# A change to a kernel

A Trainium2 kernel in raw Bass. Each change is traced through the code before it is run; then its result is given, and at the end why.

## The inputs

From the reference program:

~~~python
kernel_name = 'mk_decoder_postln_d1_seqx_r4_8a495b'
~~~

The reference program's inputs, by name, type and shape:

~~~text
x: float32 [4, 512, 256]
ctx_1024: float32 [4, 1601, 256]
L0_attn_in_proj_w: float32 [768, 256]
L0_attn_in_proj_b: float32 [768]
L0_attn_out_proj_w: float32 [256, 512]
L0_attn_out_proj_b: float32 [256]
L0_attn_dyn_w: float32 [240, 256]
L0_attn_dyn_b: float32 [240]
L0_xattn_w_q: float32 [256, 1024]
L0_xattn_w_kv: float32 [256, 2048]
L0_xattn_w_out: float32 [1024, 256]
L0_xattn_b_out: float32 [256]
L0_ffn_Wg: float32 [256, 8]
L0_ffn_W1: float32 [8, 256, 512]
L0_ffn_b1: float32 [8, 512]
L0_ffn_W2: float32 [8, 512, 256]
L0_ffn_b2: float32 [8, 256]
~~~

## The kernel

This version passes the check below. Parts that the changes do not touch are left out, as marked.

~~~python
from contextlib import ExitStack
import concourse.bass as bass
from concourse import mybir
P = 128
F32 = mybir.dt.float32
F32R = mybir.dt.float32r
U32 = mybir.dt.uint32
ALU = mybir.AluOpType
ACT = mybir.ActivationFunctionType
AX = mybir.AxisListType
B, N, E = 4, 512, 256
EC = E // P
NC = N // P
M = 1601
SH_, SD = 16, 16
TAPS, PAD_L = 15, 7
XH, XD = 16, 64
PAIRS = XH // 2
QUADS = XH // 4
MT = (M + P - 1) // P
M_LAST = M - (MT - 1) * P
CW = 402
KC0 = [0, CW, 2 * CW, M - CW]
NE, HID, TOPK = 8, 512, 2
# ... lines 25 to 30 left out
def sems(ctx, nc, names):
    return {n: ctx.enter_context(nc.semaphore(n)) for n in names.split()}
def need(eng, sem, value):
    if not isinstance(value, int) or value > 0:
        eng.wait_ge(sem, value)
def self_attention(nc, a, X, consts, loads, x1_hi, x1_lo):
    ident, ones, neghalf = consts["ident"], consts["ones"], consts["neghalf"]
    with ExitStack() as ctx:
        def sb(name, shape, dt=F32):
            return ctx.enter_context(nc.sbuf_tensor("sa_" + name, shape, dt))
# ... lines 41 to 71 left out
        st = sb("st", [P, B, 6])
# ... lines 73 to 89 left out
        def run(steps, order):
            for c in range(NC + 2):
                for name in order.split():
                    step, d = steps[name[0]]
# ... lines 94 to 99 left out
        def _(sp):
# ... lines 101 to 104 left out
            for c in range(NC):
# ... lines 106 to 110 left out
                if c == 0:
                    sp.dma_start(bias[:, 0:QKV], a["b_in"].broadcast_to([P, QKV])).then_inc(s["b_in"], 16)
                    sp.dma_start(bias[:, QKV:ALLW], a["b_dyn"].broadcast_to([P, DYN])).then_inc(s["b_in"], 16)
                    sp.dma_start(X[:], a["x"].rearrange("(t p) e -> p t e", p=P)).then_inc(s["res_in"], 16)
                    sp.dma_start(bo[:], a["b_o"].broadcast_to([P, E])).then_inc(s["res_in"], 16)
                    sp.dma_start(xbo[:], a["b_xo"].broadcast_to([P, E])).then_inc(s["res_in"], 16)
# ... lines 117 to 127 left out
        def _(pool):
# ... lines 129 to 138 left out
            def conv(c, t):
                w = tap[:, t, :, PAD_L - t:PAD_L - t + B].rearrange("p h i -> p i h")
                for i in range(B):
                    ins = nc.gpsimd.tensor_tensor(
                        cprod[:, i].rearrange("p (h d) -> p h d", d=SD),
                        qkv[:, c % 2, i, 2 * E:3 * E].rearrange("p (h d) -> p h d", d=SD),
                        w[:, i].unsqueeze(2).broadcast_to([P, SH_, SD]), ALU.mult)
# ... lines 146 to 150 left out
                need(pool, s["cat_tr"], B * (c - 1) + t + 1)
# ... lines 152 to 159 left out
            def add_output_bias(c):
                for t in range(B):
                    pool.wait_ge(s["x1_tr"], B * c + t + 1)
                    nc.gpsimd.tensor_tensor(X[:, t * NC + c], X[:, t * NC + c], xbo[:], ALU.add)
            split_x(0)
            split_x(1)
            for c in range(NC):
                logits = qkv[:, c % 2, :, QKV:ALLW].rearrange("p t (h k) -> p t h k", k=TAPS)
                pool.wait_ge(s["tap_max"], c + 1)
                for t in range(B):
                    ins = nc.gpsimd.tensor_tensor(tap[:, t], logits[:, t],
                                                  tmx[:, t].unsqueeze(2).broadcast_to([P, SH_, TAPS]), ALU.subtract)
                ins.then_inc(s["tap_sub"], 1)
                pool.wait_ge(s["tap_inv"], c + 1)
                for t in range(B):
                    ins = nc.gpsimd.tensor_tensor(tap[:, t], tap[:, t],
                                                  tden[:, t].unsqueeze(2).broadcast_to([P, SH_, TAPS]), ALU.mult)
# ... lines 177 to 190 left out
        def _(pe):
# ... lines 192 to 202 left out
            def project(c, t):
# ... lines 204 to 206 left out
                for h in range(2):
# ... lines 208 to 212 left out
                    for q, (xx, ww) in enumerate(((xT_hi, w_hi), (xT_lo, w_hi), (xT_hi, w_lo))):
# ... lines 214 to 238 left out
            def project_out(c, t):
# ... lines 240 to 244 left out
                need(pe, s["y_ready"], n)
                for q, (cc, ww) in enumerate(((cat_hi, wo_hi), (cat_lo, wo_hi), (cat_hi, wo_lo))):
# ... lines 247 to 250 left out
            def turn_x1(c, t):
                n = B * c + t
                pe.wait_ge(s["x1_done"], n + 1)
                need(pe, s["x1_lo_done"], n)
                for k in range(EC):
                    ins = nc.tensor.transpose(ps_x1[:, k * P:(k + 1) * P], X[:, t * NC + c, k * P:(k + 1) * P],
                                              ident[:])
                ins.then_inc(s["x1_tr"], 1)
            steps = dict(P=(project, 1), C=(turn_cat, -1), O=(project_out, -1), X=(turn_x1, -2))
            for t in range(B):
                project(0, t)
            run(steps, "C0 X0 C1 P0 X1 O0 C2 P1 P2 X2 O1 C3 X3 O2 O3 P3")
        @block.scalar
        def _(act):
# ... lines 265 to 269 left out
            def exp_taps(c):
                act.wait_ge(s["tap_sub"], c + 1)
                nc.scalar.activation(tap[:], tap[:], ACT.Exp).then_inc(s["tap_exp"], 1)
            def exp_scores(c):
                act.wait_ge(s["score_sub"], c + 1)
                nc.scalar.activation(sc[:], sc[:], ACT.Exp, scale=SD ** -0.5).then_inc(s["score_exp"], 1)
            def high_cat(c, t):
                n = B * c + t
                act.wait_ge(s["cat_tr"], n + 1)
                need(act, s["out_mm"], n - 1)
# ... lines 280 to 312 left out
            steps = dict(P=(take, 1), C=(high_cat, -1), X=(high_x1, -2), T=(exp_taps, 0), E=(exp_scores, 0), S=(split_x, 2))
            run(steps, "C0 X0 C1 X1 C2 T P0 X2 E P1 C3 S X3 P2 P3")
        @block.vector
        def _(dve):
# ... lines 317 to 335 left out
            for part, cols in enumerate((slice(0, QKV), slice(QKV, ALLW))):
# ... lines 337 to 339 left out
            low = slice(32, 64)
# ... lines 341 to 352 left out
            def tap_maxima(c):
                dve.wait_ge(s["qkv_ready"], 2 * B * (c + 1))
                logits = qkv[:, c % 2, :, QKV:ALLW].rearrange("p t (h k) -> p t h k", k=TAPS)
                nc.vector.tensor_reduce(tmx[:], logits, AX.X, ALU.max).then_inc(s["tap_max"], 1)
            def attend(c, part):
                q, k, v = (qkv[:, c % 2, :, j * E:(j + 1) * E] for j in range(3))
                if part == 0:
                    need(dve, s["attn_done"], c)
                    for t in range(B):
                        ins = nc.vector.tensor_tensor(prod[:, t].rearrange("p (i e) -> p i e", e=E), k,
                                                      q[:, t].unsqueeze(1).broadcast_to([P, B, E]), ALU.mult)
                    link(ins)
                elif part == 1:
                    link(nc.vector.tensor_reduce(sc[:].rearrange("p t i h -> p (t i h)"),
                                                 prod[:].rearrange("p t (g d) -> p (t g) d", d=SD), AX.X, ALU.add))
                    link(nc.vector.tensor_reduce(mx[:], sc[:].rearrange("p t i h -> p t h i"), AX.X, ALU.max))
                    nc.vector.tensor_tensor(sc[:], sc[:], mx[:].unsqueeze(2).broadcast_to([P, B, B, SH_]),
                                            ALU.subtract).then_inc(s["score_sub"], 1)
                elif part == 2:
                    dve.wait_ge(s["tap_exp"], c + 1)
                    link(nc.vector.tensor_reduce(tden[:], tap[:], AX.X, ALU.add))
                    nc.vector.reciprocal(tden[:], tden[:]).then_inc(s["tap_inv"], 1)
                elif part == 3:
                    dve.wait_ge(s["score_exp"], c + 1)
                    link(nc.vector.tensor_reduce(den[:], sc[:].rearrange("p t i h -> p t h i"), AX.X, ALU.add))
                    link(nc.vector.reciprocal(den[:], den[:]))
                    link(nc.vector.tensor_tensor(sc[:], sc[:], den[:].unsqueeze(2).broadcast_to([P, B, B, SH_]),
                                                 ALU.mult))
                elif part == 4:
                    for t in range(B):
                        ins = nc.vector.tensor_tensor(
                            prod[:, t].rearrange("p (i h d) -> p i h d", h=SH_, d=SD),
                            v.rearrange("p i (h d) -> p i h d", d=SD),
                            sc[:, t].unsqueeze(3).broadcast_to([P, B, SH_, SD]), ALU.mult)
                    link(ins)
                else:
                    link(nc.vector.tensor_tensor(prod[:, :, 0:2 * E], prod[:, :, 0:2 * E], prod[:, :, 2 * E:4 * E],
                                                 ALU.add))
                    need(dve, s["cat_tr"], B * c)
# ... lines 392 to 398 left out
            def residual(c, t):
# ... lines 400 to 402 left out
                elif t == 0:
                    dve.wait_ge(s["x1_done"], n)
                dve.wait_ge(s["out_mm"], n + 1)
                nc.vector.tensor_tensor(y[:, t], ps_out[:, 0:E], X[:, t * NC + c], ALU.add).then_inc(s["y_ready"], 1)
# ... lines 407 to 414 left out
            def normalise(c):
                dve.wait_ge(s["rstd_done"], c + 1)
                for t in range(B):
                    nc.vector.tensor_scalar(X[:, t * NC + c], y[:, t], mv[:, t, 0:1], rstd[:, t:t + 1],
# ... lines 419 to 422 left out
                if n >= 2:
                    dve.wait_ge(x1_out[n % 2], 32 * (n // 2))
                nc.vector.tensor_tensor(x1s_lo[:, n % 2], ps_x1[:, 0:E].rearrange("p (k n) -> p k n", k=EC),
                                        x1s_hi[:, n % 2].bitcast(F32), ALU.subtract).then_inc(s["x1_lo_done"], 1)
            steps = dict(W=(split_out, 0), A=(attend, 0), M=(tap_maxima, 1), C=(low_cat, -1), R=(residual, -1),
                         V=(statistics, -1), N=(normalise, -1), X=(low_x1, -2))
            tap_maxima(0)
            run(steps, "A0 X0 C0 C1 A1 A2 X1 R0 C2 A3 W X2 R1 C3 X3 R2 A4 R3 V A5 M N")
RING = 3
RING_JOBS = ("K", "Q", "MX", "SH", "V", "RS", "OP")
NPB = 7
MX_BEFORE = (0, 0, 0, 0, 1, 0, 0, 1, 0, 0, 1, 0, 1)
MX_BEHIND = (0, 1, 1, 1, 1, 1, 1, 1, 1, 1, 1, 1, 1)
def pexp_buffer(t):
    return NPB - 1 if t == MT - 1 else t % (NPB - 1)
def maxima_of(p):
    return [[("MX", p, c, h, q) for h in range(2)] for c in range(4) for q in range(NC)]
def first_keys(p):
    return [("K", p, 0), ("Q", p), ("K", p, 1)]
def first_round():
    steps = [("LDC",), ("LDA",), ("LDB",), ("X1",), ("WA",), ("CX", 0), ("CX", 1), ("WB",)] + first_keys(0)
    steps += [("K", 0, 2), ("K", 0, 3)]
    todo = maxima_of(0)
    for t in range(MT):
        for _ in range(2 if t < len(todo) - MT else 1):
            steps += todo.pop(0)
        steps.append(("V", t))
    for group in todo:
        steps += group
    return steps + [("SH", 0)] + first_keys(1)
def block(p, more, maxima, tail):
    steps = []
    def some(k):
        for _ in range(k):
            if maxima:
                steps.extend(maxima.pop(0))
# ... lines 459 to 464 stand in the diff
        if t % 2 == 1 and t >= 3:
            steps += [("PV", p, t - 3), ("PV", p, t - 2)]
        steps.extend(behind)
    some(len(maxima))
    steps += [("PV", p, t) for t in range(MT - 3, MT)]
    return steps + tail
def chain(p, back):
    return {3: ([("RS", p)], []), 4: ([], [("R1", p, 0)]), 5: ([], [("R1", p, 1)]), 6: ([], [("R1", p, 2)]),
            7: ([], [("R1", p, 3), ("R2", p)]), 8: ([], [("R3", p), ("R4", p)]),
            9: ([], [("OP", p, 0, back), ("OP", p, 1, back)])}
def join(*parts):
    out = {}
    for part in parts:
        for t, (before, behind) in part.items():
            b, e = out.get(t, ((), ()))
            out[t] = (list(b) + list(before), list(e) + list(behind))
    return out
def one_round(first=False, batch_ends=False, last=False):
    own = {1: ([], [("K", 1, 2), ("K", 1, 3)])}
    loads = {0: ([], ([] if last else [("LDB",)]) + [("LDA",)]), 10: ([], [("WA",)])}
    if batch_ends:
        loads = join(loads, {0: ([], [("LDC",)]), 2: ([], [("X1",)]), 5: ([], [("CX", 0)]), 8: ([], [("CX", 1)])})
    tail = [("SH", 1)] + ([] if last else first_keys(0))
    steps = block(0, join(own, loads, {} if first else chain(1, 1)), maxima_of(1), tail)
    if last:
        end = [("RS", 1)] + [("R1", 1, k) for k in range(4)] + [("R2", 1), ("R3", 1), ("R4", 1),
                                                               ("OP", 1, 0, 0), ("OP", 1, 1, 0)]
        return steps + block(1, chain(0, 0), [], end)
    nxt = {1: ([], [("K", 0, 2), ("K", 0, 3)]), 6: ([], [("WB",)])}
    values = {t: ([], [("V", t - 3), ("V", t - 2)]) for t in range(3, MT, 2)}
    tail = [("SH", 0)] + [("V", t) for t in range(MT - 3, MT)] + first_keys(1)
    return steps + block(1, join(nxt, values, chain(0, 0)), maxima_of(0), tail)
class Count:
    def __init__(self, before, steps, prev):
        self.before, self.here, self.prev, self.jobs, self.njobs = before, {}, prev, {}, 0
        self.prologue = not prev
        self.total = {}
        for st in steps:
            for k in self.keys(st, None):
                self.total[k] = self.total.get(k, 0) + 1
    def keys(self, st, _):
        out = [st[0]]
        if st[0] == "PV" and st[2] >= 1:
            out.append("ADD")
        if st[0] == "PV" and st[2] == MT - 1:
            out.append("COPY")
        if st[0] in RING_JOBS:
            out.append("ring%d" % (self.njobs % RING))
# ... lines 513 to 516 left out
    def of(self, key):
        return self.before.get(key, 0) + self.here.get(key, 0)
    def slot(self):
        return self.njobs % RING
    def job(self, st):
        if st in self.jobs:
            slot, n = self.jobs[st]
            return slot, self.before.get("ring%d" % slot, 0) + n
        slot, n = self.prev[st]
        return slot, self.before.get("ring%d" % slot, 0) + n
    def take(self, st):
        for k in self.keys(st, None):
            self.here[k] = self.here.get(k, 0) + 1
            if k.startswith("ring"):
                self.jobs[st] = (int(k[4:]), self.here[k])
    def left(self):
        return {st: (slot, n - self.total["ring%d" % slot]) for st, (slot, n) in self.jobs.items()}
def walk(eng, handle):
    def run(i, steps, before, prev):
        n = Count(before, steps, prev)
        n.start()
        for st in steps:
# ... lines 539 to 543 left out
    zero = run(0, one_round(first=True), opening.total, opening.left())
    left = zero.left()
    per_inner, per_ending = Count({}, inner, left).total, Count({}, ending, left).total
    def before(inners, endings):
        return {k: opening.total.get(k, 0) + zero.total.get(k, 0) + inners * per_inner.get(k, 0)
                + endings * per_ending.get(k, 0) for k in set(per_ending) | set(opening.total)}
    with eng.Fori(0, B - 1) as b:
        with eng.Fori(0, QUADS - 2) as j:
            run(QUADS * b + 1 + j, inner, before(3 * b + j, b), left)
        run(QUADS * b + 3, ending, before(3 * b + 2, b), left)
        run(QUADS * b + 4, inner, before(3 * b + 2, b + 1), left)
    with eng.Fori(0, QUADS - 2) as j:
        run(QUADS * (B - 1) + 1 + j, inner, before(3 * (B - 1) + j, B - 1), left)
    run(QUADS * B - 1, one_round(last=True), before(3 * B - 1, B - 1), left)
WA_W = EC * (P + P + 2 * P) + 2 * E
WB_W = EC * 2 * P
class FirstLoads:
    def __init__(self, nc, ctx):
        self.ctx_raw, self.wa_raw, self.wb_raw = (
            ctx.enter_context(nc.sbuf_tensor(n, shape, F32))
# ... lines 564 to 570 left out
def cross_attention(nc, a, X, consts, loads, x1_hi, x1_lo):
    ctx_raw, wa_raw, wb_raw = loads.ctx_raw, loads.wa_raw, loads.wb_raw
    ident, ones = consts["ident"], consts["ones"]
    with ExitStack() as ctx:
        def sb(name, shape, dt=F32):
            return ctx.enter_context(nc.sbuf_tensor("xa_" + name, shape, dt))
# ... lines 577 to 579 left out
        wb_hi, wb_lo = sb("wb_hi", [P, WB_W], F32R), sb("wb_lo", [P, WB_W], F32R)
        xh, xl = sb("xh", [P, EC, N], F32R), sb("xl", [P, EC, N], F32R)
        k_hi = [sb(f"k_hi{p}", [P, M], F32R) for p in range(2)]
        k_lo = [sb(f"k_lo{p}", [P, M], F32R) for p in range(2)]
        q_hi = [sb(f"q_hi{p}", [P, N], F32R) for p in range(2)]
        q_lo = [sb(f"q_lo{p}", [P, N], F32R) for p in range(2)]
        q_neg = [sb(f"q_neg{p}", [P, N], F32R) for p in range(2)]
        row_one = sb("row_one", [P, P], F32R)
        v = sb("v", [P, MT, 4 * XD])
        pexp = sb("pexp", [P, NPB, 2, N])
        total = [sb(f"total{p}", [P, 2, N]) for p in range(2)]
        parts = sb("parts", [P, 2, NC, 4])
        negmax = sb("negmax", [P, NC, P])
        pv_sb, sums, inv, att = (sb(x, [P, N]) for x in ("pv_sb", "sums", "inv", "att"))
        att_hi, att_lo = sb("att_hi", [P, N], F32R), sb("att_lo", [P, N], F32R)
        ps_s = ctx.enter_context(nc.psum_tensor("ps_s", [P, 2, 2, N], F32))
        ps_pv = ctx.enter_context(nc.psum_tensor("ps_pv", [P, N], F32))
        ps_ring = ctx.enter_context(nc.psum_tensor("ps_ring", [P, RING, 512], F32))
        s = sems(ctx, nc, "ones_set zero_set scores_ready exp_done pv_done add_done pv_copied att_ready "
                          "k_hi_done q_hi_done shift_ready x1_in ctx_hi_done ctx_lo_done "
                          "wa_hi_done wa_lo_done wb_hi_done wb_lo_done att_done att_hi_done filled0 filled1 filled2 "
                          "drained0 drained1 drained2 inv_ready")
        s.update(loads.sems)
        filled = [s[f"filled{r}"] for r in range(RING)]
        drained = [s[f"drained{r}"] for r in range(RING)]
        block = ctx.enter_context(nc.Block())
        def w_a(t, part, k):
            at = (k * P, EC * P + k * P, 2 * EC * P + k * 2 * P)[part]
            return t[:, at:at + (2 * P if part == 2 else P)]
        def w_b(t, part, k):
            return t[:, part * EC * P + k * P:part * EC * P + (k + 1) * P]
        def w_kq(hi, p, part, k):
            return w_a(wa_hi if hi else wa_lo, part, k) if p == 0 else w_b(wb_hi if hi else wb_lo, part, k)
        def w_out(t, p):
            at = EC * 4 * P + p * E
            return t[:, at:at + E]
        def rows(t):
# ... lines 617 to 622 stand in the diff
            return m // MT * (MT - 1) + max(m % MT, 1)
        def next_batch(i):
            return (i + 1) // QUADS
        def pack_at(i):
            return i % QUADS
        @block.sync
        def _(sp):
            def handle(i, n, st):
                kind = st[0]
                if n.prologue and kind in ("LDC", "LDA", "LDB"):
                    return
                if kind == "LDC":
                    need(sp, s["ctx_lo_done"], n.of("CX"))
                    sp.dma_start(ctx_raw[:], a["ctxT"][bass.ds(next_batch(i), 1)]
                                 .rearrange("b (k p) m -> p (b k) m", p=P)).then_inc(s["ctx_in"], 16)
                elif kind == "LDA":
                    need(sp, s["wa_lo_done"], n.of("WA"))
                    sp.dma_start(wa_raw[:], a["pack_a"][bass.ds(pack_at(i), 1)].rearrange("b p w -> p (b w)"))\
                        .then_inc(s["wa_in"], 16)
                elif kind == "LDB":
                    need(sp, s["wb_lo_done"], n.of("WB"))
                    sp.dma_start(wb_raw[:], a["pack_b"][bass.ds(pack_at(i), 1)].rearrange("b p w -> p (b w)"))\
                        .then_inc(s["wb_in"], 16)
                elif kind == "X1":
                    if not n.prologue:
                        slot, c = n.job(("K", 1, 3))
                        sp.wait_ge(filled[slot], c)
                    for dst, src in ((xh, x1_hi), (xl, x1_lo)):
                        sp.dma_start(dst[:].bitcast(F32), src[bass.ds(next_batch(i), 1)]
                                     .rearrange("b p k n -> p (b k) n")).then_inc(s["x1_in"], 16)
            walk(sp, handle)
        @block.tensor
        def _(pe):
            def take_bank(n):
                r = n.slot()
                need(pe, drained[r], n.of("ring%d" % r))
                return r
            def project(out, terms):
                for q, (w, x) in enumerate(terms):
                    ins = nc.tensor.matmul(out, w, x, start=q == 0, stop=q == len(terms) - 1)
                return ins
            def handle(i, n, st):
# ... lines 665 to 681 stand in the diff
                        need(pe, s["pv_copied"], n.of("COPY"))
                        if p == 0:
                            r, c = n.job(("V", MT - 1))
                            pe.wait_ge(drained[r], c)
                    pe.wait_ge(s["exp_done"], n.of("PV") + 1)
                    m, buf = rows(t), pexp_buffer(t)
                    for h in range(2):
                        at = (2 * p + h) * XD
                        ins = nc.tensor.matmul(ps_pv[half(h), :], v[0:m, t, at:at + XD], pexp[0:m, buf, h, :],
                                               start=t == 0, stop=t == MT - 1)
                    ins.then_inc(s["pv_done"], 1)
                elif kind == "K":
                    p, c = st[1:]
                    r = take_bank(n)
                    if c == 0:
                        if p == 0:
                            pe.wait_ge(s["ctx_lo_done"], n.of("CX"))
                            pe.wait_ge(s["wa_lo_done"], n.of("WA"))
                        else:
                            pe.wait_ge(s["wb_lo_done"], n.of("WB"))
                    cols = slice(KC0[c], KC0[c] + CW)
                    terms = [(w_kq(wh, p, 0, k), (ctx_hi if ch else ctx_lo)[:, k, cols])
                             for wh, ch in ((1, 1), (0, 1), (1, 0)) for k in range(EC)]
                    project(ps_ring[:, r, 0:CW], terms).then_inc(filled[r], 1)
                elif kind == "Q":
                    p = st[1]
                    r = take_bank(n)
                    pe.wait_ge(s["x1_in"], 32 * n.of("X1"))
                    terms = [(w_kq(wh, p, 1, k), (xh if ch else xl)[:, k, :])
                             for wh, ch in ((1, 1), (0, 1), (1, 0)) for k in range(EC)]
                    project(ps_ring[:, r, :], terms).then_inc(filled[r], 1)
                elif kind == "MX":
                    p, c, h, q = st[1:]
                    r = take_bank(n)
                    kr, kc = n.job(("K", p, c))
                    pe.wait_ge(drained[kr], kc)
                    if c == 0:
                        qr, qc = n.job(("Q", p))
                        pe.wait_ge(drained[qr], qc)
                    nc.tensor.matmul(ps_ring[:, r, 0:CW], q_hi[p][half(h), q * P:(q + 1) * P],
                                     k_hi[p][half(h), KC0[c]:KC0[c] + CW], start=True, stop=True)\
                        .then_inc(filled[r], 1)
                elif kind == "SH":
                    r = take_bank(n)
                    pe.wait_ge(s["shift_ready"], 2 * (n.of("SH") + 1))
                    for q in range(NC):
                        ins = nc.tensor.matmul(ps_ring[:, r, q * P:(q + 1) * P], negmax[:, q, :], ident[:],
                                               start=True, stop=True)
                    ins.then_inc(filled[r], 1)
                elif kind == "V":
                    t = st[1]
                    r = take_bank(n)
                    m, ms = rows(t), slice(t * P, t * P + rows(t))
                    terms = [((ctx_hi if ch else ctx_lo)[:, k, ms], w_a(wa_hi if wh else wa_lo, 2, k))
                             for wh, ch in ((1, 1), (0, 1), (1, 0)) for k in range(EC)]
                    project(ps_ring[0:m, r, 0:4 * XD], terms).then_inc(filled[r], 1)
                elif kind == "RS":
                    p = st[1]
                    r = take_bank(n)
                    pe.wait_ge(s["add_done"], n.of("ADD"))
                    for h in range(2):
                        ins = nc.tensor.matmul(ps_ring[half(h), r, :], ones[:, 0:XD], total[p][:, h, :],
                                               start=True, stop=True)
                    ins.then_inc(filled[r], 1)
                elif kind == "OP":
                    p, j = st[1:3]
                    r = take_bank(n)
                    pe.wait_ge(s["att_ready"], n.of("R4"))
                    for q in range(2):
                        cs = slice((2 * j + q) * P, (2 * j + q + 1) * P)
                        terms = [(att_hi[:, cs], w_out(wa_hi, p)), (att_lo[:, cs], w_out(wa_hi, p)),
# ... lines 753 to 775 stand in the diff
                    nc.scalar.copy(pv_sb[:], ps_pv[:]).then_inc(s["pv_copied"], 1)
                elif kind == "K":
                    p, c = st[1:]
                    r = n.slot()
                    act.wait_ge(filled[r], n.of("ring%d" % r) + 1)
                    skip = 3 * CW - KC0[3] if c == 3 else 0
                    nc.scalar.copy(k_hi[p][:, KC0[c] + skip:KC0[c] + CW], ps_ring[:, r, skip:CW])\
                        .then_inc(s["k_hi_done"], 1)
                elif kind == "Q":
                    p = st[1]
                    r = n.slot()
                    act.wait_ge(filled[r], n.of("ring%d" % r) + 1)
                    nc.scalar.copy(q_hi[p][:], ps_ring[:, r, :]).then_inc(s["q_hi_done"], 1)
                elif kind == "RS":
                    r = n.slot()
                    act.wait_ge(filled[r], n.of("ring%d" % r) + 1)
                    need(act, s["inv_ready"], n.of("R1"))
                    nc.scalar.copy(sums[:], ps_ring[:, r, :]).then_inc(drained[r], 1)
                elif kind == "R3":
                    act.wait_ge(s["att_done"], n.of("R3") + 1)
                    nc.scalar.copy(att_hi[:], att[:]).then_inc(s["att_hi_done"], 1)
                elif kind == "SH":
                    p = st[1]
                    r = n.slot()
                    act.wait_ge(filled[r], n.of("ring%d" % r) + 1)
                    nc.scalar.copy(q_neg[p][:], ps_ring[:, r, :]).then_inc(drained[r], 1)
                elif kind == "V":
                    t = st[1]
                    r = n.slot()
                    act.wait_ge(filled[r], n.of("ring%d" % r) + 1)
                    nc.scalar.copy(v[0:rows(t), t, :], ps_ring[0:rows(t), r, 0:4 * XD]).then_inc(drained[r], 1)
                elif kind == "CX":
                    k = st[1]
                    act.wait_ge(s["ctx_in"], 16 * n.of("LDC"))
                    if k == 0 and not n.prologue:
                        r, c = n.job(("K", 1, 3))
                        act.wait_ge(filled[r], c)
                    nc.scalar.copy(ctx_hi[:, k], ctx_raw[:, k]).then_inc(s["ctx_hi_done"], 1)
                elif kind == "WA":
                    act.wait_ge(s["wa_in"], 16 * n.of("LDA"))
                    nc.scalar.copy(wa_hi[:], wa_raw[:]).then_inc(s["wa_hi_done"], 1)
                elif kind == "WB":
                    act.wait_ge(s["wb_in"], 16 * n.of("LDB"))
                    nc.scalar.copy(wb_hi[:], wb_raw[:]).then_inc(s["wb_hi_done"], 1)
            walk(act, handle)
        def add(pool, n, st):
            p, t = st[1:]
            m, buf, b0 = rows(t), pexp_buffer(t), pexp_buffer(0)
            pool.wait_ge(s["exp_done"], n.of("PV") + 1)
            need(pool, s["add_done"], n.of("ADD"))
            first = pexp[0:m, b0] if t == 1 else total[p][0:m]
            nc.gpsimd.tensor_tensor(total[p][0:m], first, pexp[0:m, buf], ALU.add).then_inc(s["add_done"], 1)
        @block.gpsimd
        def _(pool):
            def handle(i, n, st):
                kind = st[0]
                if kind == "PV" and st[2] >= 1:
                    add(pool, n, st)
                elif kind == "CX" and st[1] == 0:
                    k = st[1]
                    pool.wait_ge(s["ctx_hi_done"], n.of("CX") + 1)
                    nc.gpsimd.tensor_tensor(ctx_lo[:, k], ctx_raw[:, k], ctx_hi[:, k].bitcast(F32), ALU.subtract)\
                        .then_inc(s["ctx_lo_done"], 1)
                elif kind == "WA":
                    pool.wait_ge(s["wa_hi_done"], n.of("WA") + 1)
                    nc.gpsimd.tensor_tensor(wa_lo[:], wa_raw[:], wa_hi[:].bitcast(F32), ALU.subtract)\
                        .then_inc(s["wa_lo_done"], 1)
                elif kind == "WB":
                    pool.wait_ge(s["wb_hi_done"], n.of("WB") + 1)
                    nc.gpsimd.tensor_tensor(wb_lo[:], wb_raw[:], wb_hi[:].bitcast(F32), ALU.subtract)\
                        .then_inc(s["wb_lo_done"], 1)
            walk(pool, handle)
        @block.vector
        def _(dve):
# ... lines 850 to 858 stand in the diff
                if kind == "CX" and st[1] == 1:
                    dve.wait_ge(s["ctx_hi_done"], n.of("CX") + 1)
                    nc.vector.tensor_tensor(ctx_lo[:, 1], ctx_raw[:, 1], ctx_hi[:, 1].bitcast(F32), ALU.subtract)\
                        .then_inc(s["ctx_lo_done"], 1)
                elif kind == "K":
                    p, c = st[1:]
                    r = n.slot()
                    skip = 3 * CW - KC0[3] if c == 3 else 0
                    cols = slice(KC0[c] + skip, KC0[c] + CW)
                    dve.wait_ge(s["k_hi_done"], n.of("K") + 1)
                    nc.vector.tensor_tensor(k_lo[p][:, cols], ps_ring[:, r, skip:CW],
                                            k_hi[p][:, cols].bitcast(F32), ALU.subtract).then_inc(drained[r], 1)
                elif kind == "Q":
                    p = st[1]
                    r = n.slot()
                    dve.wait_ge(s["q_hi_done"], n.of("Q") + 1)
                    nc.vector.tensor_tensor(q_lo[p][:], ps_ring[:, r, :], q_hi[p][:].bitcast(F32), ALU.subtract)\
                        .then_inc(drained[r], 1)
                elif kind == "MX":
                    p, c, h, q = st[1:]
                    r = n.slot()
                    dve.wait_ge(filled[r], n.of("ring%d" % r) + 1)
                    nc.vector.tensor_reduce(parts[:, h, q, c:c + 1], ps_ring[:, r, 0:CW], AX.X, ALU.max)\
                        .then_inc(drained[r], 1)
                elif kind == "SH":
# ... lines 884 to 891 stand in the diff
                        r, c = n.job(("RS", st[1]))
                        dve.wait_ge(drained[r], c)
                        need(dve, s["att_done"], n.of("R2"))
                    cs = slice(st[2] * N // 4, (st[2] + 1) * N // 4)
                    nc.vector.reciprocal(inv[:, cs], sums[:, cs]).then_inc(s["inv_ready"], 1)
                elif kind == "R2":
                    dve.wait_ge(s["inv_ready"], n.of("R1"))
                    dve.wait_ge(s["pv_copied"], n.of("R2") + 1)
                    need(dve, s["att_ready"], n.of("R4"))
                    nc.vector.tensor_tensor(att[:], pv_sb[:], inv[:], ALU.mult).then_inc(s["att_done"], 1)
                elif kind == "R4":
                    dve.wait_ge(s["att_hi_done"], n.of("R4") + 1)
                    nc.vector.tensor_tensor(att_lo[:], att[:], att_hi[:].bitcast(F32), ALU.subtract)\
                        .then_inc(s["att_ready"], 1)
                elif kind == "OP":
                    p, j, back = st[1:]
                    r = n.slot()
                    dve.wait_ge(filled[r], n.of("ring%d" % r) + 1)
                    xs = X[:, bass.ds((i - back) // QUADS * NC + 2 * j, 2), :].rearrange("p t e -> p (t e)")
                    nc.vector.tensor_tensor(xs, ps_ring[:, r, :], xs, ALU.add).then_inc(drained[r], 1)
            walk(dve, handle)
ASG = TOPK * B * NC
NBK = B * N * TOPK // P + NE - 1
YROWS = TOPK * B * N + NBK * P
def experts(nc, a, X, consts, out):
    ident, ones, neghalf = consts["ident"], consts["ones"], consts["neghalf"]
    T = B * NC
    BF16 = mybir.dt.bfloat16
    x2 = nc.dram_tensor("x2", [B * N, E], F32, kind="Internal").ap()
    ybuf = nc.dram_tensor("ybuf", [YROWS, E], F32, kind="Internal").ap()
    with ExitStack() as ctx:
        def sb(name, shape, dt=F32):
            return ctx.enter_context(nc.sbuf_tensor("ex_" + name, shape, dt))
        WW = EC * HID + HC * E
        w_hi = sb("w_hi", [P, NE, WW], F32R)
        w_lo = sb("w_lo", [P, NE, WW], F32R)
# ... lines 928 to 933 left out
        st_, mv, rstd = sb("st", [P, T, 6]), sb("mv", [P, T, 2]), sb("rstd", [P, T])
# ... lines 935 to 958 left out
        col = sb("col", [P, 1])
# ... lines 960 to 978 left out
        s = sems(ctx, nc, "const_in w_in0 w_in1 w_hi_done w_lo_done var_ready rstd_half rstd_ready x_done x2_out xT_tr "
                          "xT_done gate_mm gate_sub gate_exp zero_set b1_tr b_hi_done b_ready consts_done mask_ready rank_mm "
# ... lines 981 to 990 left out
        def tiles(b):
            return slice(NC * b, NC * (b + 1))
        @block.sync
        def _(sp):
# ... lines 995 to 998 left out
            for b in range(B):
                sp.wait_ge(s["x_done"], NC * (b + 1))
                sp.dma_start(x2.rearrange("(t p) e -> p t e", p=P)[:, tiles(b), :], X[:, tiles(b), :])\
# ... lines 1002 to 1011 left out
            for b in range(B):
                sp.wait_ge(s["fdone"], NC * (b + 1))
                sp.dma_start(out[b].rearrange("(t p) e -> p t e", p=P), X[:, tiles(b), :]).then_inc(s["stored"], 16)
            sp.wait_ge(s["stored"], 16 * B)
        @block.gpsimd
        def _(pool):
# ... lines 1018 to 1020 left out
            nc.gpsimd.iota(col[:], pattern=[[0, 1]], base=1, channel_multiplier=1, allow_small_or_imprecise_dtypes=True)
# ... lines 1022 to 1071 left out
        def _(pe):
# ... lines 1073 to 1079 left out
            for t in range(T):
                pe.wait_ge(s["x_done"], t + 1)
                need(pe, s["xT_done"], t - 1)
                for k in range(EC):
                    ins = nc.tensor.transpose(ps_x[:, t % 2, k * P:(k + 1) * P], X[:, t, k * P:(k + 1) * P], ident[:])
# ... lines 1085 to 1106 left out
            def turn_x(q):
                pe.wait_ge(g_in[q % 3], 16 * (q // 3 + 1))
                need(pe, s["xb_done"], q - 1)
# ... lines 1110 to 1113 left out
            def first_layer(q):
# ... lines 1115 to 1117 left out
                need(pe, s["h_copied"], q - 1)
                terms = [(x, w, k) for x, w in ((xb_hi, w_hi), (xb_lo, w_hi), (xb_hi, w_lo)) for k in range(EC)]
                for n, (x, w, k) in enumerate(terms):
# ... lines 1121 to 1126 left out
            def turn_h(q):
                pe.wait_ge(s["h_copied"], q + 1)
                need(pe, s["h_done"], q - 1)
# ... lines 1130 to 1132 left out
            def second_layer(q):
                e = experts_of[q]
                pe.wait_ge(s["h_done"], q + 1)
                need(pe, s["y_copied"], q - 1)
                nc.tensor.matmul(ps_y[:, q % 2, 0:E], sel[:, q % 2], bx[:, HID:HID + E], start=True, stop=False)
                terms = [(h, w, c) for h, w in ((h_hi, w_hi), (h_hi, w_lo), (h_lo, w_hi)) for c in range(HC)]
                for n, (h, w, c) in enumerate(terms):
                    at = EC * HID + c * E
                    ins = nc.tensor.matmul(ps_y[:, q % 2, 0:E], h[:, q % 2, c * P:(c + 1) * P],
                                           w[:, bass.ds(e, 1), at:at + E].rearrange("p a n -> p (a n)"),
# ... lines 1143 to 1157 left out
        def _(act):
            act.wait_ge(s["zero_set"], 1)
            nc.scalar.copy(bx[:], zero[:, 0:1].broadcast_to([P, HID + E]))
# ... lines 1161 to 1167 left out
            for t in range(T):
                act.wait_ge(s["xT_tr"], t + 1)
                need(act, s["gate_mm"], t - 1)
                nc.scalar.copy(xT_f[:, t % 2].rearrange("p k n -> p (k n)"), ps_x[:, t % 2, 0:E]).then_inc(s["xT_done"], 1)
            act.wait_ge(s["gate_sub"], 1)
            nc.scalar.activation(probs[:], probs[:], ACT.Exp).then_inc(s["gate_exp"], 1)
# ... lines 1174 to 1178 left out
            def take_x(q):
                act.wait_ge(s["xb_tr"], q + 1)
                need(act, s["h_mm"], q - 1)
                nc.scalar.copy(xb_hi[:, q % 2], ps_x[:, q % 2, 0:E]).then_inc(s["xb_hi_done"], 1)
                need(act, s["y_mm"], q - 1)
                nc.scalar.copy(sel[:, q % 2], pick[:, q:q + 1].bitcast(F32).broadcast_to([P, P])).then_inc(s["sel_done"], 1)
            def take_h(q):
                act.wait_ge(s["h_mm"], q + 1)
                need(act, s["h_tr"], q - 1)
                nc.scalar.copy(h_f[:, q % 2], ps_h[:, q % 2]).then_inc(s["h_copied"], 1)
            def high_h(q):
                act.wait_ge(s["h_tr"], q + 1)
                need(act, s["y_mm"], q - 1)
# ... lines 1192 to 1200 left out
        def _(dve):
# ... lines 1202 to 1206 left out
            nc.vector.memset(zero[:], 0.0).then_inc(s["zero_set"], 1)
            def statistics(t0, sem):
                for t in range(t0, t0 + NC):
                    ins = nc.vector.bn_stats(st_[:, t], X[:, t])
# ... lines 1211 to 1214 left out
            def normalise(t0, sem):
                for t in range(t0, t0 + NC):
                    nc.vector.tensor_scalar(X[:, t], X[:, t], mv[:, t, 0:1], rstd[:, t:t + 1],
                                            ALU.subtract, ALU.mult).then_inc(sem, 1)
            def over_experts(x):
                return x.unsqueeze(2).broadcast_to([P, T, NE])
# ... lines 1221 to 1227 left out
            link(nc.vector.tensor_reduce(gred[:], logits, AX.X, ALU.max))
            nc.vector.tensor_tensor(probs[:], logits, over_experts(gred[:]), ALU.subtract).then_inc(s["gate_sub"], 1)
            dve.wait_ge(s["gate_exp"], 1)
            link(nc.vector.tensor_reduce(gred[:], probs[:], AX.X, ALU.add))
# ... lines 1232 to 1243 left out
            for j in range(TOPK):
                ins = nc.vector.tensor_tensor(hot[:, j], iota[:, 0:NE].unsqueeze(1).broadcast_to([P, T, NE]),
# ... lines 1246 to 1250 left out
            nc.vector.tensor_tensor(norm[:], top[:, :, 0:TOPK], gred[:].unsqueeze(2).broadcast_to([P, T, TOPK]), ALU.mult)
# ... lines 1252 to 1259 left out
            link(nc.vector.tensor_tensor(steps16[:], count[:].unsqueeze(2).broadcast_to([P, NE, T]), steps16[:], ALU.is_gt))
            link(nc.vector.tensor_reduce(blocks[:], steps16[:], AX.X, ALU.add))
# ... lines 1262 to 1266 left out
            link(nc.vector.tensor_tensor(run[:], run[:], before_e[:].unsqueeze(2).broadcast_to([P, NE, T]), ALU.add))
# ... lines 1268 to 1273 left out
            link(nc.vector.tensor_reduce(pos[:], picked[:].rearrange("p j t e -> p (j t) e"), AX.X, ALU.add))
# ... lines 1275 to 1279 left out
            link(nc.vector.tensor_tensor(one_q[:], iota[:, 0:NBK].unsqueeze(1).broadcast_to([P, ASG, NBK]),
                                         quo[:].unsqueeze(2).broadcast_to([P, ASG, NBK]), ALU.is_equal))
            nc.vector.tensor_scalar(val_q[:, :, 0], one_q[:], col[:], None, ALU.mult).then_inc(s["val_done"], 1)
            nc.vector.tensor_tensor(val_q[:, :, 1], one_q[:], iota_a[:].unsqueeze(2).broadcast_to([P, ASG, NBK]), ALU.mult)\
                .then_inc(s["val_done"], 1)
            for n in range(0, ASG, 8):
                nc.vector.tensor_tensor(one_r[:, n:n + 8], iota[:].unsqueeze(1).broadcast_to([P, 8, P]),
                                        rem[:, n:n + 8].unsqueeze(2).broadcast_to([P, 8, P]), ALU.is_equal)\
                    .then_inc(s["one_r_done"], 1)
            link(nc.vector.tensor_tensor(past[:], ends[:].unsqueeze(1).broadcast_to([P, NBK, NE]),
                                         iota[:, 0:NBK].unsqueeze(2).broadcast_to([P, NBK, NE]), ALU.is_le))
            link(nc.vector.tensor_reduce(eid[:], past[:], AX.X, ALU.add))
            link(nc.vector.tensor_scalar(eid[:], eid[:], float(NE - 1), None, ALU.min))
            nc.vector.tensor_copy(eidi[:], eid[:])
            nc.vector.tensor_tensor(pick[:], eid[:], row_of[:].broadcast_to([P, NBK]), ALU.is_equal)
# ... lines 1295 to 1311 left out
            def take_x(q):
                dve.wait_ge(s["xb_hi_done"], q + 1)
                need(dve, s["h_mm"], q - 1)
                nc.vector.tensor_tensor(xb_lo[:, q % 2], ps_x[:, q % 2, 0:E], xb_hi[:, q % 2].bitcast(F32), ALU.subtract)\
                    .then_inc(s["xb_done"], 1)
            def low_h(q):
                dve.wait_ge(s["h_hi_done"], q + 1)
                need(dve, s["y_mm"], q - 1)
# ... lines 1320 to 1335 left out
            for b in range(B):
                for t in range(NC * b, NC * (b + 1)):
                    dve.wait_ge(s["first_added"], t + 1)
                    link(nc.vector.scalar_tensor_tensor(out=X[:, t], in0=back[:, T + t], scalar=norm[:, t, 1:2], in1=X[:, t],
                                                        op0=ALU.mult, op1=ALU.add))
                    ins = nc.vector.tensor_tensor(X[:, t], X[:, t], back[:, t], ALU.add)
# ... lines 1342 to 1348 left out
def build(nc, a, out):
    with ExitStack() as ctx:
        X = ctx.enter_context(nc.sbuf_tensor("X", [P, B * NC, E], F32))
# ... lines 1352 to 1354 left out
        with ExitStack() as early:
            loads = FirstLoads(nc, early)
            self_attention(nc, a, X, consts, loads, x1_hi, x1_lo)
            cross_attention(nc, a, X, consts, loads, x1_hi, x1_lo)
        experts(nc, a, X, consts, out)
def layout(i):
    import numpy as np
    f = {k: np.asarray(v) for k, v in i.items()}
    q, k = f["L0_xattn_w_q"], f["L0_xattn_w_kv"][:, :XH * XD]
    v, o = f["L0_xattn_w_kv"][:, XH * XD:], f["L0_xattn_w_out"]
    def cols(w, quad, pair=None):
        lo = quad * 4 * XD if pair is None else (quad * 2 + pair) * 2 * XD
        w = w[:, lo:lo + (4 if pair is None else 2) * XD]
        return w.reshape(EC, P, -1).transpose(1, 0, 2).reshape(P, -1)
    def rows(quad, pair):
        return o[(quad * 2 + pair) * P:(quad * 2 + pair + 1) * P]
    nxt = [(j + 1) % QUADS for j in range(QUADS)]
    pack_a = np.stack([np.concatenate([cols(k, n, 0), cols(q, n, 0), cols(v, n), rows(j, 0), rows(j, 1)], 1)
                       for j, n in enumerate(nxt)])
# ... lines 1374 to 1402 left out
~~~

## The check

Each version is built for the chip and then run in the instruction-level simulator with its race detector on. The run must end, and the outputs must be finite and agree with the reference within bounds. A version can fail by a data race, a semaphore race, a deadlock, NaN or inf, wrong values, a read of memory that it has not written, or a refusal by the build. The simulator fills memory that was never written with NaN and refuses most reads of bytes that still belong to an earlier tile.

## Change 1, to the kernel above

~~~diff
--- before.py
+++ after.py
@@ -459,6 +459,8 @@
     for t in range(MT):
         some(MX_BEFORE[t])
         steps.append(("S", p, t))
+        if t % 2 == 1 or t == MT - 1:
+            steps.append(("SX", p, t - t % 2))
         some(MX_BEHIND[t])
         before, behind = more.get(t, ((), ()))
         steps.extend(before)
@@ -617,6 +619,10 @@
             return M_LAST if t == MT - 1 else P
         def half(p64):
             return slice(0, XD) if p64 == 0 else slice(XD, P)
+        def buf_of(p, t):
+            return (p * MT + t) % 2
+        def shifted_with(t):
+            return (t,) if t == MT - 1 else (t, t + 1)
         def user_before(p, t):
             return p * MT + t - (MT if t == MT - 1 else NPB if t < NPB - 1 else NPB - 1)
         def adds_through(m):
@@ -665,17 +671,24 @@
                 kind = st[0]
                 if kind == "S":
                     p, t = st[1:]
+                    need(pe, s["exp_done"], n.of("S") - 1)
+                    m, ms = rows(t), slice(t * P, t * P + rows(t))
+                    for q, (kk, qq) in enumerate(((k_hi[p][:, ms], q_hi[p]), (k_lo[p][:, ms], q_hi[p]),
+                                                  (k_hi[p][:, ms], q_lo[p]))):
+                        for h in range(2):
+                            nc.tensor.matmul(ps_s[0:m, buf_of(p, t), h, :], kk[half(h)], qq[half(h), :],
+                                             start=q == 0, stop=False)
+                elif kind == "SX":
+                    p, t = st[1:]
                     if t == 0:
                         r, c = n.job(("SH", p))
                         pe.wait_ge(drained[r], c)
-                    need(pe, s["exp_done"], n.of("S") - 1)
-                    m, ms = rows(t), slice(t * P, t * P + rows(t))
-                    for q, (kk, qq) in enumerate(((k_hi[p][:, ms], q_hi[p]), (k_lo[p][:, ms], q_hi[p]),
-                                                  (k_hi[p][:, ms], q_lo[p]), (row_one[:, 0:m], q_neg[p]))):
-                        for h in range(2):
-                            ins = nc.tensor.matmul(ps_s[0:m, t_of(n), h, :], kk[half(h)], qq[half(h), :],
-                                                   start=q == 0, stop=q == 3)
-                    ins.then_inc(s["scores_ready"], 1)
+                    both = shifted_with(t)
+                    for g, (u, h) in enumerate((u, h) for u in both for h in range(2)):
+                        at, m = slice(32 * g, 32 * g + 32), rows(u)
+                        ins = nc.tensor.matmul(ps_s[0:m, buf_of(p, u), h, :], row_one[at, 0:m], q_neg[p][at, :],
+                                               start=False, stop=True)
+                    ins.then_inc(s["scores_ready"], len(both))
                 elif kind == "PV":
                     p, t = st[1:]
                     if t == 0:
@@ -753,23 +766,22 @@
                                  (att_hi[:, cs], w_out(wa_lo, p))]
                         ins = project(ps_ring[:, r, q * E:(q + 1) * E], terms)
                     ins.then_inc(filled[r], 1)
-            def t_of(n):
-                return n.here.get("S", 0) % 2
             pe.wait_ge(s["ones_set"], 1)
             walk(pe, handle)
         @block.scalar
         def _(act):
             def handle(i, n, st):
                 kind = st[0]
-                if kind == "S":
-                    p, t = st[1:]
-                    act.wait_ge(s["scores_ready"], n.of("S") + 1)
-                    m, buf, prev = rows(t), pexp_buffer(t), user_before(p, t)
+                if kind == "SX":
+                    p = st[1]
+                    act.wait_ge(s["scores_ready"], n.of("S"))
                     first = n.before.get("S", 0)
-                    need(act, s["pv_done"], first + prev + 1)
-                    need(act, s["add_done"], n.before.get("ADD", 0) + adds_through(prev))
-                    nc.scalar.activation(pexp[0:m, buf], ps_s[0:m, (p * MT + t) % 2], ACT.Exp, scale=XD ** -0.5)\
-                        .then_inc(s["exp_done"], 1)
+                    for t in shifted_with(st[2]):
+                        m, buf, prev = rows(t), pexp_buffer(t), user_before(p, t)
+                        need(act, s["pv_done"], first + prev + 1)
+                        need(act, s["add_done"], n.before.get("ADD", 0) + adds_through(prev))
+                        nc.scalar.activation(pexp[0:m, buf], ps_s[0:m, buf_of(p, t)], ACT.Exp, scale=XD ** -0.5)\
+                            .then_inc(s["exp_done"], 1)
                 elif kind == "PV" and st[2] == MT - 1:
                     act.wait_ge(s["pv_done"], n.of("PV") + 1)
                     need(act, s["att_done"], n.of("R2"))
@@ -850,9 +862,9 @@
             nc.vector.memset(negmax[:], 0.0)
             nc.vector.memset(att[:], 0.0).then_inc(s["zero_set"], 1)
             dve.wait_ge(s["zero_set"], 1)
-            for h in range(2):
-                nc.vector.memset(att[h * XD:h * XD + 1, 0:P], 1.0).then_inc(s["zero_set"], 1)
-            dve.wait_ge(s["zero_set"], 3)
+            for g in range(4):
+                nc.vector.memset(att[32 * g:32 * g + 1, 0:P], 1.0).then_inc(s["zero_set"], 1)
+            dve.wait_ge(s["zero_set"], 5)
             nc.vector.tensor_copy(row_one[:], att[:, 0:P]).then_inc(s["ones_set"], 1)
             def handle(i, n, st):
                 kind = st[0]
@@ -884,8 +896,9 @@
                     p = st[1]
                     r, c = n.job(("MX", p, 3, 1, NC - 1))
                     dve.wait_ge(drained[r], c)
-                    for h, col in ((0, 0), (1, XD)):
-                        nc.vector.tensor_reduce(negmax[:, :, col:col + 1], parts[:, h], AX.X, ALU.max, negate=True)\
+                    for h in range(2):
+                        nc.vector.tensor_reduce(negmax[:, :, 32 * h::XD].rearrange("p q g -> p g q"),
+                                                parts[:, h].unsqueeze(1).broadcast_to([P, 2, NC, 4]), AX.X, ALU.max, negate=True)\
                             .then_inc(s["shift_ready"], 1)
                 elif kind == "R1":
                     if st[2] == 0:
~~~

### Trace

1. Hunks in order.
 - `block`: a new step `("SX", p, t - t % 2)` follows `S` at odd t and at t = 12.
 - Helpers: `buf_of` and `shifted_with`.
 - PE: `S` keeps three product terms into `ps_s`. `SX` adds the shift from 32-row slices of `row_one` and `q_neg`, and increments `scores_ready` by `len(both)`. The `drained` wait on the SH job moves to `SX`.
 - ACT: the `S` handler becomes `SX`, with one or two exps behind one wait.
 - DVE setup: four memsets, and `zero_set` reaches 5.
 - DVE `SH`: each reduce writes two columns of `negmax`.

2. Tile counts. MT = 13 and M_LAST = 65. A block gives S0, S1, SX0, S2, S3, SX2, ..., S10, S11, SX10, S12, SX12. `shifted_with(12)` is `(12,)`, the others give pairs, so `scores_ready` gains 13 per block. ACT waits for `n.of("S")`: 2 at the first SX, 8 at SX6, 13 at SX12. The numbers agree.

3. Is a `ps_s` buffer overwritten early? `need(pe, s["exp_done"], n.of("S") - 1)`: S2 needs 1, S3 needs 2, S12 needs 11, and S of block 1, t = 0 (global 13, buffer 1) needs 12. Each value is the exp of the tile two back, which used the same buffer. The awaited exp always belongs to an earlier SX, so no cycle arises.

4. Shift layout. `negmax[:, :, 32 * h::XD]` names columns 0, 64 for head 0 and 32, 96 for head 1. The SH matmul turns columns into rows, so `q_neg` rows 0, 32, 64, 96 hold h0, h1, h0, h1. In SX, g = 0..3 is (t,0), (t,1), (t+1,0), (t+1,1), which matches. `row_one` is one at rows 32g and zero elsewhere. The reduce input is `[P, 2, NC, 4]` with a zero step and its output `[P, 2, NC]`, so the shapes agree. Values are right.

5. Setup. The `att` memset raises `zero_set` to 1, four more to 5, and `dve.wait_ge(s["zero_set"], 5)` precedes the copy. Starts 0, 32, 64, 96 are quadrant starts.

6. With the SH wait moved, what protects `k_lo` and `q_lo` for S0? PE itself waited at every MX on `drained[kr]` and, for c = 0, on `drained[qr]`. All maxima of p precede the SH of p in the tail. `q_neg` is first read in SX0, behind the moved wait. Closed.

7. `pexp` reuse. Exp 7 needs PV1, emitted at t = 3; exps 10 and 11 need PV4 and PV5, emitted at t = 7, before SX10. Exp 12 uses buffer 6, last read by the previous block's PV12. Adds follow the same steps. No deadlock.

8. Row tiles. For t = 12, S's last matmul on rows 64..127 writes bank (b, 1), and SX's g = 1 on rows 32..63 writes the same bank with no wait between. The Trainium skill's PSUM page says two TensorE writes from different row tiles of one tiling mode into one bank × quadrant can collide. The original kept `half(h)` rows with bank h. For pairs, g = 2 likewise writes (b', 0) from rows 64..95 after S wrote it from rows 0..63. This is a possible bank conflict if the two are in one tiling mode; whether the detector sees it is not shown.

9. The increment of 2 on a matmul: the Trainium skill's overview says compute semaphores increment by 1. Whether the builder refuses another value is not shown, so this remains a smaller risk.

10. The exp wait also served other steps: ACT's old wait at every S proved that PE had passed everything before that S. Which ACT writes leaned on it? ACT's `WA` is `act.wait_ge(s["wa_in"], 16 * n.of("LDA"))`, then `nc.scalar.copy(wa_hi[:], wa_raw[:])`. It has no wait of its own on PE's readers of `wa_hi`. Those are `V`, `K`/`Q` of p = 0, and `OP` through `w_out(wa_hi, p)`.

11. Trace block 0 of an inner round, where `join(own, loads, chain(1, 1))` applies. `chain` places `OP` 0 and 1 at t = 9 and `loads` places `WA` at t = 10.
 - Before: S9, MX, PV6, PV7, OP0, OP1, S10, MX, WA. ACT at S10 waited on `scores_ready` for S10. PE matmuls complete in program order, so both OPs had finished reading `wa_hi` before the copy.
 - After: S9, SX8, MX, PV6, PV7, OP0, OP1, S10, MX, WA, S11, SX10. ACT at t = 9 waits only for SX8, which PE issues before OP0. At S10 ACT has no handler. ACT goes from exp 9 straight to WA.

12. Can another wait close that gap? ACT has no branch for MX or OP, and its PV branch acts only at t = 12. The two exps of SX8 wait on `scores_ready`, on PV2 and PV3 of this block, and on adds, all before OP. The `wa_in` DMA was issued at t = 0 behind `wa_lo_done`, which says nothing about OP. `R3` on ACT (t = 8) waits on `att_done`, also ahead of OP. OP itself waits on `att_ready` from R4 and on ring slots. Nothing orders the OP reads of `wa_hi` before ACT's overwrite.

13. Pool's `WA` writes `wa_lo` after `wa_hi_done`, and OP also reads `w_out(wa_lo, p)`. Pool's adds for PV6 and PV7 wait only on `exp_done` and `add_done`, so that write is unordered too. The first round has no chain in block 0; every later round has this shape. If the copy wins, OP also uses the next pack's rows, giving wrong values.

14. Other ACT writes. CX k = 0 at t = 8 waits on `filled` of K(1,3) itself. WB at t = 6 follows SX4, which is behind the K(1,2) and K(1,3) of block 0 that read `wb_hi`. Both close.

15. Forecast: the lost ordering between OP's reads of `wa_hi`/`wa_lo` and the WA overwrite is a missing edge on every schedule, in each round after the first. It ranks above the possible row-tile bank conflict, itself the same class, and above the increment of 2. A race report is expected.

Verdict before the run: it fails with a data race (chance of passing: 8 in 100).

### Result

The version failed with a data race.

~~~text
RaceCondition: Single-core race (core 0)
READ(xa_wa_hi) without proper synchronization with prior op WRITE(xa_wa_hi) which is Activation instruction #180, but this READ is only synchronized with Activation instructions through #177.
Prior Instruction I-7587 : ACT TensorCopy wait:S[wa_in]>=R[Activation_tmp_7584] out=[dt.float32r@xa_wa_hi_set:[[1536, 128], [1, 1536]]] in=[dt.float32@wa_raw_set:[[1536, 128], [1, 1536]]]  update:S[wa_hi_done]++1
Current Instruction I-3090 :  PE Matmult wait:S[att_ready]>=R[PE_tmp_3087] out=[dt.float32@ps_ring_set+512:[[1536, 128], [1, 256]]] in=[dt.float32r@xa_wa_hi_set+1280:[[1536, 128], [1, 256]], dt.float32r@xa_att_hi_set:[[512, 128], [1, 128]]] start_tensor_calc=True stop_tensor_calc=False tile_size=(128, 128) tile_position=(0, 0) 
  Fil
~~~

## Trying a fix

Steps 10 to 13 found this fault. The message's `xa_wa_hi` offset 1280 is `w_out` for p = 1, read by the first matmul of OP(1, 0); Activation #180 is the WA copy. #178 and #179 fit exps 8 and 9, and #177 the R3 copy. WA must again follow an ACT wait passed after both OPs.

~~~diff
--- before.py
+++ after.py
@@ -484,5 +484,5 @@
 def one_round(first=False, batch_ends=False, last=False):
     own = {1: ([], [("K", 1, 2), ("K", 1, 3)])}
-    loads = {0: ([], ([] if last else [("LDB",)]) + [("LDA",)]), 10: ([], [("WA",)])}
+    loads = {0: ([], ([] if last else [("LDB",)]) + [("LDA",)]), 11: ([], [("WA",)])}
     if batch_ends:
         loads = join(loads, {0: ([], [("LDC",)]), 2: ([], [("X1",)]), 5: ([], [("CX", 0)]), 8: ([], [("CX", 1)])})
~~~

WA now follows SX10, whose `scores_ready` increment PE makes after both OPs, so the ACT copy and the Pool write behind `wa_hi_done` are ordered. K(0, 0) of the next pack stays later, in the tail. Exps 10 and 11 need only PV and add steps of t = 7, so no cycle arises. All counts stay. The run already passed a whole round, so the row tiles and the increment of 2 weigh little; a later batch-end fault remains possible. Chance of passing: 88 in 100.

The patched version passed the check.

The run bears out the new place of `WA`; the patched version was not run on a chip. It cures the fault with a real edge and keeps the change whole. `WA` now also follows exps 10 and 11, in the first round too, where block 0 has no OP to order. By the code, a wait in ACT's `WA` branch on the `filled` slot of the second OP would also serve, left out in the first round, which has no such job. Exps 10 and 11 do not need "only" those steps: they also wait on `scores_ready`.

## Why change 1 failed

The rule is that a buffer may be overwritten only behind a wait that covers its last reads on the other engine. It comes from the overview page, which says that engines are ordered only through semaphores. Before the change, ACT's `act.wait_ge(s["scores_ready"], n.of("S") + 1)` at S10 stood between both OPs and `WA`. On a chip OP could read the next pack's rows.

The trace in hindsight. The forecast before the first run was right. Steps 10 to 13 decided it, with the missing wait found in step 11. Step 14 is false where it says "CX k = 0 at t = 8": `5: ([], [("CX", 0)])` puts it at t = 5, and t = 8 is k = 1, behind it on ACT. Its closure still holds. Step 11's two listings leave out the maxima between OP1 and S10 (`MX_BEFORE[10]` is 1); ACT has no branch for MX, so its conclusion stands.

The patched version keeps step 9's increment of 2, so the build and simulator accept it; on a chip it is not run. It also keeps step 8's row-tile writes. The simulator accepts them. Step 13's `wa_lo` race is real by the code, though the message names only `wa_hi`; the patch orders it too, through `wa_hi_done`.

To carry over. When a wait is moved to a later or merged step, list every buffer access on that engine between the old and new places, and every access on other engines that was ordered through one of them. Check that each still has an edge, direct or through other engines, from the accesses it must follow, here `OP` before `WA` on ACT and before Pool's write of `wa_lo`.
